# A change to a kernel

A Trainium2 kernel in raw Bass. Each change is traced through the code before it is run; then its result is given, and at the end why.

## The kernel

This version passes the check below. Parts that the changes do not touch are left out, as marked.

~~~python
from contextlib import ExitStack
import concourse.bass as bass
from concourse import mybir
F32 = mybir.dt.float32
F32R = mybir.dt.float32r
BF16 = mybir.dt.bfloat16
I32 = mybir.dt.int32
U32 = mybir.dt.uint32
ALU = mybir.AluOpType
ACT = mybir.ActivationFunctionType
AX = mybir.AxisListType
P = 128
BANK = 512
MASKED = -1e30
LN_EPS = 1e-5
class Shapes:
    def __init__(self, x, w_k, w_g, w_1):
        self.T, self.D = x.shape[1], x.shape[2]
        self.H, self.DH = w_k.shape[0], w_k.shape[1]
        self.NT = self.T // P
        self.NC = self.T // BANK
        self.TPC = BANK // P
        self.PAIRS = self.H * self.DH // P
# ... lines 24 to 30 stand in the diff
    pool.affine_select(out=tile, in_=tile, compare_op=ALU.not_equal, fill=1.0, base=0,
                       pattern=[[-1, P]], channel_multiplier=1).then_inc(ready, 1)
RING = 5
TURNED = 4
def attention_plan(PAIRS, NT, NC, TPC):
    STEPS = NT // 2
    ROWS = 4 * STEPS
    def row(u):
# ... lines 39 to 67 left out
    for q, (p, j) in enumerate(everything):
# ... lines 69 to 76 left out
        last = ("act", "exp", p, 4 * j + 3, n - 1)
# ... lines 78 to 113 left out
    for s, (_, after) in steps.items():
# ... lines 115 to 119 left out
    ended, running, banks, turns, last, now = set(), [], [], [None, None], None, 0.0
# ... lines 121 to 154 left out
def attention(nc, shp, keep, x_in, w_k, w_q, w_v, w_o, fetch):
    T, D, DH, NT, NC, TPC, PAIRS = shp.T, shp.D, shp.DH, shp.NT, shp.NC, shp.TPC, shp.PAIRS
    x, ident = keep["x"], keep["ident"]
    SCALE = float(DH) ** -0.5
    STEPS = NT // 2
    order, row, chunks, width, turned, fixer, run_of = attention_plan(PAIRS, NT, NC, TPC)
# ... lines 161 to 175 left out
    with ExitStack() as ctx:
        def sb(name, shape, dt=F32):
            return ctx.enter_context(nc.sbuf_tensor("at_" + name, shape, dt))
        sems = []
        def sem(name):
            sems.append(nc.alloc_semaphore("at_" + name))
            return sems[-1]
        ps = [ctx.enter_context(nc.psum_tensor(f"at_ps{i}", [P, BANK], F32)) for i in range(8)]
# ... lines 184 to 189 left out
        xnT = sb("xnT", [D, T])
# ... lines 191 to 199 left out
        xn = prob[1][2][:, 0:NT * D].rearrange("p (t d) -> p t d", d=D)
# ... lines 201 to 210 left out
        s_stat, s_aggr, s_std, s_rstd, s_xn = (sem(n) for n in ("s_stat", "s_aggr", "s_std", "s_rstd", "s_xn"))
# ... lines 212 to 215 left out
        s_low, s_gap, s_factor, s_part, s_total, s_rinv = (sem(n) for n in ("s_low", "s_gap", "s_factor", "s_part", "s_total", "s_rinv"))
        s_scale, s_fix = sem("s_scale"), {e: sem("s_fix_" + e) for e in ("pool", "dve")}
        s_turn = [sem(f"s_turn{h}") for h in range(2)]
        s_probT = [sem(f"s_probT{h}") for h in range(2)]
        s_value, s_zT, s_o, s_add, s_add2 = sem("s_value"), sem("s_zT"), sem("s_o"), sem("s_add"), sem("s_add2")
        N_SET = 4 * PAIRS // TPC + NC
        with nc.Block() as block:
            @block.sync
            def _(sp):
                sp.dma_start(x[:, :, :], x_in[0].rearrange("(t p) d -> p t d", p=P)).then_inc(s_xin, 16)
                for i, (n, w) in enumerate((("q", w_q), ("k", w_k), ("v", w_v))):
                    sp.dma_start(wnat[n], w.rearrange("h f d -> (h f) d").rearrange("(a p) d -> p a d", p=P)).then_inc(s_win[i], 16)
                sp.dma_start(wnat_o, w_o).then_inc(s_win[3], 16)
                for _, p, c in order["sp"]:
                    cols = slice(c * BANK, (c + 1) * BANK)
                    sp.wait_ge(s_lo, count_of["dve", "low", p, c, 1])
# ... lines 232 to 239 stand in the diff
                make_identity(pool, identb[:, :], s_c1, s_const)
                pool.memset(maskb[:, :], 0.0).then_inc(s_c2, 1)
                pool.wait_ge(s_c2, 1)
                pool.affine_select(out=maskb[:, :], in_=maskb[:, :], compare_op=ALU.is_ge, fill=MASKED, base=0,
                                   pattern=[[-1, P]], channel_multiplier=1).then_inc(s_const, 1)
                for it in order["pool"]:
                    kind, p, j = it[:3]
                    n, k, q = chunks(j), j % 2, STEPS * p + j
                    if kind == "gap":
                        pool.wait_ge(s_low, count_of["dve", "peak", p, j])
                        pool.tensor_tensor(gap[:, k, :, 0:n], low[:, k, :].unsqueeze(2).to_broadcast([P, 4, n]), nmax[:, k, :, 0:n],
                                           ALU.subtract).then_inc(s_gap, 1)
# ... lines 252 to 412 left out
            def _(pe):
# ... lines 414 to 440 left out
                for it in order["pe"]:
# ... lines 442 to 484 left out
                    elif kind == "out":
# ... lines 486 to 489 left out
                        for i in range(2):
                            last = pe.matmul(ring[use_of[it] % RING][:, i * D:(i + 1) * D], zT[q % 2][:, i * P:(i + 1) * P], wo[:, p, :],
# ... lines 492 to 498 left out
                    elif kind == "vproject":
                        m = it[2]
                        free_bank(it)
                        for b in range(TPC):
                            t = m * TPC + b
                            last = pe.matmul(ring[use_of[it] % RING][:, b * P:(b + 1) * P], xnT[:, t * P:(t + 1) * P], wT["v"][:, p, :],
# ... lines 505 to 508 left out
def layernorm_steps(keep, shp, stats, mv, rstd, s_stat, s_aggr, s_std, s_rstd):
# ... lines 510 to 519 left out
    def on_scalar(act):
        act.wait_ge(s_aggr, shp.NT)
        act.activation(rstd[:, :], mv[:, :, 1], ACT.Sqrt, bias=keep["eps"][:, 0:1]).then_inc(s_std, 1)
    return on_vector, on_scalar
def skewed(eng, tiles, ring, offsets, emit):
    deepest = max(offsets.values())
    head = -(-(deepest + ring) // ring) * ring
    def peeled(steps):
        for n in steps:
            for stage, off in offsets.items():
                if 0 <= n - off < tiles:
                    emit(stage, 0, n - off)
    peeled(range(head))
    with eng.Fori(head // ring, tiles // ring) as turn:
        for phase in range(ring):
            for stage, off in offsets.items():
                emit(stage, turn, phase - off)
# ... lines 537 to 549 stand in the diff
        sems = []
        def sem(name):
            sems.append(nc.alloc_semaphore(tag + name))
            return sems[-1]
        ps = [ctx.enter_context(nc.psum_tensor(f"{tag}ps{i}", [P, BANK], F32)) for i in range(8)]
        stats, rstd, mv = sb("stats", [P, NT, 6]), sb("rstd", [P, NT]), keep["mv"]
# ... lines 556 to 632 stand in the diff
                def link(ins):
                    links[0] += 1
                    ins.then_inc(s_chain, 1)
                    dve.wait_ge(s_chain, links[0])
                def gate_weights(c):
                    if c == 0:
                        dve.wait_ge(s_wg, 16)
                        link(dve.tensor_tensor(wg2[:, :], wg[:, :], wg[:, :], ALU.mult))
                        dve.tensor_reduce(wgs[:, :], wg2[:, :], AX.X, ALU.add).then_inc(s_wgsq, 1)
                    elif c == 1:
                        dve.wait_ge(s_wgr, 1)
                        link(dve.tensor_scalar(wgr[:, :], wgr[:, :], 1e-4, None, ALU.max))
                        link(dve.reciprocal(wgr[:, :], wgr[:, :]))
                        dve.tensor_scalar(wgn[:, :], wg[:, :], wgr[:, 0:1], None, ALU.mult).then_inc(s_wgn, 1)
                    elif c == 2:
                        dve.wait_ge(s_wgTp, 1)
                        dve.tensor_copy(wredT[:, :], gateT_ps[:, 0:D])
                        dve.tensor_copy(wgnT[:, :], gateT_ps[:, D:D + E]).then_inc(s_wgT, 1)
                    else:
# ... lines 652 to 728 stand in the diff
            def _(act):
                for c in range(NC):
                    if not has_stats:
# ... lines 732 to 804 stand in the diff
    D, NT = shp.D, shp.NT
    HL, DL = shp.HL, D // shp.HL
    VX = HL * (DL + 1)
    OUTER = D * (DL + 1)
    EPS = 1e-6
    U = 2
    x, ident = keep["x"], keep["ident"]
    with ExitStack() as ctx:
        def sb(name, shape, dt=F32):
            return ctx.enter_context(nc.sbuf_tensor("li_" + name, shape, dt))
# ... lines 815 to 817 left out
        def sem(name):
            sems.append(nc.alloc_semaphore("li_" + name))
            return sems[-1]
        sums_ps = ctx.enter_context(nc.psum_tensor("li_sums", [P, 3 * BANK], F32))
        xT_ps, z_ps, qT_ps, st_ps, y_ps = (ctx.enter_context(nc.psum_tensor("li_" + n, [P, BANK], F32))
# ... lines 823 to 833 left out
        xn, xT = pair("xn", [P, D]), pair("xT", [D, P])
        neg, ex = pair("neg", [P, 2 * D]), pair("ex", [P, 2 * D])
# ... lines 836 to 839 left out
        den, o, oT = sb("den", [P, HL]), pair("o", [P, HL, DL]), pair("oT", [P, P])
        s_in, s_bias, s_bout = sem("s_in"), sem("s_bias"), sem("s_bout")
        s_c, s_const, s_init = sem("s_c"), sem("s_const"), sem("s_init")
        s_stat, s_aggr, s_std, s_rstd = sem("s_stat"), sem("s_aggr"), sem("s_std"), sem("s_rstd")
        s_wTp, s_wT, s_dcopy = sem("s_wTp"), sem("s_wT"), sem("s_dcopy")
        s_xn, s_xTp, s_xT, s_z, s_neg, s_ex, s_v, s_qk = (sem(n) for n in ("s_xn", "s_xTp", "s_xT", "s_z", "s_neg", "s_ex", "s_v", "s_qk"))
        s_outer, s_sums, s_prod, s_delta, s_fresh, s_state, s_inter = (
            sem(n) for n in ("s_outer", "s_sums", "s_prod", "s_delta", "s_fresh", "s_state", "s_inter"))
        s_qTp, s_qT, s_own, s_tot, s_den, s_rden, s_o, s_oTp, s_oT, s_out, s_xb, s_x = (
# ... lines 849 to 852 left out
        with nc.Block() as block:
# ... lines 854 to 877 left out
                def emit(stage, turn, c):
                    t, k = U * turn + c, c % U
                    if stage == "bias":
                        pool.wait_ge(s_xn, t + 1)
                        rows = x[:, bass.ds(t, 1), :].rearrange("p a d -> p (a d)")
                        pool.tensor_tensor(rows, rows, bo_all[:, :], ALU.add).then_inc(s_xb, 1)
                    elif stage == "state":
                        pool.wait_ge(s_dcopy, t + 1)
                        pool.tensor_tensor(fresh[k][:, :], mine[k][:, :], block_mask[:, :, :].rearrange("p h e -> p (h e)"), ALU.mult).then_inc(s_fresh, 1)
                        pool.wait_ge(s_fresh, t + 1)
                        if not first(turn, c):
                            pool.wait_ge(s_state, t)
                        pool.tensor_tensor(state[k][:, :], state[1 - k][:, :], fresh[k][:, :], ALU.add).then_inc(s_state, 1)
                    else:
                        pool.wait_ge(s_qk, t + 1)
                        pool.wait_ge(s_v, t + 1)
                        kk = qk[k][:, D:2 * D].rearrange("p (h d) -> p h d", d=DL).unsqueeze(3).to_broadcast([P, HL, DL, DL + 1])
                        vv = v1[k][:, :, :].unsqueeze(2).to_broadcast([P, HL, DL, DL + 1])
                        pool.tensor_tensor(outer[k][:, :, :, :], kk, vv, ALU.mult).then_inc(s_outer, 1)
# ... lines 897 to 940 left out
                def emit(stage, turn, c):
                    t, k = U * turn + c, c % U
                    if stage == "qT":
                        act.wait_ge(s_qTp, t + 1)
                        act.activation(qT[k][:, :], qT_ps[:, 0:P], ACT.Copy).then_inc(s_qT, 1)
                    elif stage == "delta":
                        act.wait_ge(s_delta, t + 1)
                        act.activation(mine[k][:, :], delta, ACT.Copy).then_inc(s_dcopy, 1)
                    elif stage == "xT":
                        act.wait_ge(s_xTp, t + 1)
                        act.activation(xT[k][:, :], xT_ps[:, 0:P], ACT.Copy).then_inc(s_xT, 1)
                    elif stage == "z":
                        act.wait_ge(s_z, t + 1)
                        act.activation(neg[k][:, :], z_ps[:, 0:2 * D], ACT.Relu, scale=-1.0).then_inc(s_neg, 1)
                        act.activation(v1[k][:, :, 0:DL], z_ps[:, 2 * D:3 * D].rearrange("p (h e) -> p h e", e=DL), ACT.Copy).then_inc(s_v, 1)
                        act.wait_ge(s_neg, t + 1)
                        act.activation(ex[k][:, :], neg[k][:, :], ACT.Exp, scale=-1.0).then_inc(s_ex, 1)
                    else:
                        act.wait_ge(s_oTp, t + 1)
                        act.activation(oT[k][:, :], oT_ps, ACT.Copy).then_inc(s_oT, 1)
                skewed(act, NT, U, {"qT": 2, "z": 1, "xT": 0, "delta": 2, "oT": 4}, emit)
            @block.tensor
            def _(pe):
# ... lines 964 to 970 left out
                def emit(stage, turn, c):
# ... lines 972 to 980 left out
                    elif stage == "sums":
# ... lines 982 to 988 left out
                        flat = outer[k][:, :, :, :].rearrange("p h d e -> p (h d e)")
                        for a in range(0, OUTER, BANK):
                            b = min(a + BANK, OUTER)
                            last = pe.matmul(sums_ps[:, a:b], upto[:, :], flat[:, a:b], start=True, stop=True)
# ... lines 993 to 997 left out
                    elif stage == "xT":
# ... lines 999 to 1001 left out
                        pe.transpose(xT_ps[:, 0:P], xn[k][:, :], ident[:, :]).then_inc(s_xTp, 1)
                    elif stage == "z":
# ... lines 1004 to 1007 left out
                        pe.matmul(z_ps[:, 0:3 * D], xT[k][:, :], wT[:, 0:3, :].rearrange("p a f -> p (a f)"), start=True, stop=False)
                        pe.matmul(z_ps[:, 0:3 * D], ones[:, :], b_row[:, :], start=False, stop=True).then_inc(s_z, 1)
                    else:
                        pe.wait_ge(s_o, t + 1)
                        if not first(turn, c):
                            pe.wait_ge(s_x, t)
                        pe.transpose(oT_ps, o[k][:, :, :].rearrange("p h e -> p (h e)"), ident[:, :]).then_inc(s_oTp, 1)
                skewed(pe, NT, U, {"y": 5, "qT": 2, "z": 1, "xT": 0, "sums": 2, "oT": 4}, emit)
# ... lines 1016 to 1025 stand in the diff
            dve.memset(keep["eps"][:, :], LN_EPS)
# ... lines 1027 to 1037 stand in the diff
            pool.iota(keep["prio"][:, :, :], pattern=[[0, NT], [-1, E]], base=E, channel_multiplier=0,
# ... lines 1039 to 1056 stand in the diff
                         f_w2[:, f * P:(f + 1) * P, :].rearrange("e p d -> p e d")).then_inc(keep["s_wall"], 16)
# ... lines 1058 to 1080 stand in the diff
        for n in ("s_z", "s_c", "s_scratch", "s_wall"):
            keep[n] = ctx.enter_context(nc.semaphore(n))
        fetch = prepare(nc, shp, keep, f_w1, f_b1, f_w2, f_b2, scratch_in)
        attention(nc, shp, keep, a_x, w_k, w_q, w_v, w_o, fetch)
        ffn(nc, shp, keep, "f0_", f_wred, f_wg, scratch_in[0], scratch_out[0], True)
        linear_attention(nc, shp, keep, b_wqkv, b_bqkv, b_wout, b_bout)
        ffn(nc, shp, keep, "f1_", f_wred, f_wg, scratch_in[1], scratch_out[1], False, out[0])
_INS = ['L0_attn_a_x', 'L0_attn_a_W_K', 'L0_attn_a_W_Q', 'L0_attn_a_W_V', 'L0_attn_a_W_O',
        'L0_attn_b_w_qkv', 'L0_attn_b_b_qkv', 'L0_attn_b_w_out', 'L0_attn_b_b_out',
        'L0_ffn_w_red', 'L0_ffn_wg', 'L0_ffn_w1', 'L0_ffn_b1', 'L0_ffn_w2', 'L0_ffn_b2']
_OUTS = [((1, 2048, 128), 'float32')]
def kernel(**inputs):
# ... lines 1093 to 1102 left out
    for i, (shape, dtype) in enumerate(_OUTS):
# ... lines 1104 to 1107 left out
    got = tuple(r.results[0][f"out_{i}_dram"] for i in range(len(_OUTS)))
    return got[0]
~~~

## The check

Each version is built for the chip and then run in the instruction-level simulator with its race detector on. The run must end, and the outputs must be finite and agree with the reference within bounds. A version can fail by a data race, a semaphore race, a deadlock, NaN or inf, wrong values, a read of memory that it has not written, or a refusal by the build. The simulator fills memory that was never written with NaN and refuses most reads of bytes that still belong to an earlier tile. The race detector takes semaphore waits and drains, with what follows from them, as order. Queue order serves between TensorE's matmuls and transposes, except in the row-tile case below; on another engine it does not order a compute instruction's write after an earlier compute instruction's read, whatever the distance. It also counts as data races, when nothing orders them, two engines on one PSUM bank and 32-partition quadrant, reads included; two matmuls from different row tiles of one tiling mode into one bank and quadrant; and two Pool instructions in which different Q7 cores both read or both write the same 16 partitions, the cores being counted from each operand's start partition. A wait on an engine's compute instruction covers its earlier compute instructions. Most reads of SBUF or PSUM bytes last written under another tensor's name are refused, padding included.

## Change 1, to the kernel above

~~~diff
--- before.py
+++ after.py
@@ -24,7 +24,7 @@
         self.HL = 16
         self.E, self.GD = w_g.shape
         self.FCH = w_1.shape[2] // P
-        self.SLOTS = -(-(self.NT + self.E - 1) // 4) * 4
+        self.SLOTS = self.NT + self.E - 1
 def make_identity(pool, tile, done, ready):
     pool.memset(tile, 0.0).then_inc(done, 1)
     pool.wait_ge(done, 1)
@@ -232,8 +232,8 @@
                     for h in range(2):
                         here, there = slice(DH * h, DH * (h + 1)), slice(DH * (1 - h), DH * (2 - h))
                         sp.dma_start(q_parts[h][there, :, cols].bitcast(F32), q_parts[h][here, :, cols].bitcast(F32)).then_inc(s_second[c], 16)
-                    if p == 0 and c == NC - 1:
-                        fetch(sp)
+                    if c == NC - 1:
+                        fetch(sp, p)
             @block.gpsimd
             def _(pool):
                 make_identity(pool, ident[:, :], s_c0, s_const)
@@ -537,13 +537,14 @@
     peeled(range(tiles, tiles + deepest))
 def static_tile(turn, c):
     return c if isinstance(turn, int) else None
-def ffn(nc, shp, keep, tag, w_red, w_g, scratch_in, scratch_out, has_stats, out=None):
+def ffn(nc, shp, keep, tag, w_red, w_g, scratch_in, scratch_out, has_stats, out=None, beside=None):
     T, D, NT, NC, TPC = shp.T, shp.D, shp.NT, shp.NC, shp.TPC
     E, GD, FCH, SLOTS = shp.E, shp.GD, shp.FCH, shp.SLOTS
-    x, ident, wall = keep["x"], keep["ident"], keep["wall"]
+    x, ident, wall, gate = keep["x"], keep["ident"], keep["wall"], keep["gate"]
     W1, W2, B1, B2 = keep["wall_cols"]
     WCOLS = keep["wall"].shape[2]
-    U = 4
+    U, LOADED = 4, 8
+    make_gate = has_stats
     with ExitStack() as ctx:
         def sb(name, shape, dt=F32):
             return ctx.enter_context(nc.sbuf_tensor(tag + name, shape, dt))
@@ -556,77 +557,88 @@
         xn, xnT = sb("xn", [P, NT, D + 1]), sb("xnT", [D, T])
         wred, wg = sb("wred", [D, GD]), sb("wg", [E, GD])
         wg2, wgs, wgr, wgn, wgnT = sb("wg2", [E, GD]), sb("wgs", [E, 1]), sb("wgr", [E, 1]), sb("wgn", [E, GD]), sb("wgnT", [GD, E])
-        wredT, gate = sb("wredT", [GD, D]), sb("gate", [D, E])
+        wredT = sb("wredT", [GD, D])
         lmax, sub, ex = sb("lmax", [P, NT]), sb("sub", [P, NT, E]), sb("ex", [P, NT, E])
         prio, best = sb("prio", [P, NT, E]), sb("best", [P, NT])
-        onehot = sb("onehot", [P, E, NT], BF16)
+        onehot = sb("onehot", [P, NC, E, TPC], BF16)
         den, score = sb("den", [P, NT]), sb("score", [P, NT])
-        cnt, incl, excl = sb("cnt", [P, E, NT]), sb("incl", [P, E, NT]), sb("excl", [P, E, NT])
-        over, tiles, ends, starts = sb("over", [P, E, NT]), sb("tiles", [P, E]), sb("ends", [P, E]), sb("starts", [P, E])
-        place, pos, pos_u = sb("place", [P, E, NT]), sb("pos", [P, NT]), sb("pos_u", [P, NT], U32)
-        passed, slot_f, slot_e = sb("passed", [1, SLOTS, E]), sb("slot_f", [1, SLOTS]), sb("slot_e", [1, SLOTS], I32)
-        xs = [sb(f"xs{k}", [P, D + 1]) for k in range(U)]
+        over, tiles, ends, gain = sb("over", [P, E, NT]), sb("tiles", [P, E]), sb("ends", [P, E]), sb("gain", [P, E])
+        place, pos, pos_u = sb("place", [P, NC, E, TPC]), sb("pos", [P, NT]), sb("pos_u", [P, NT], U32)
+        passed, moved = sb("passed", [1, SLOTS, E]), sb("moved", [1, SLOTS, E])
+        slot_f, slot_e = sb("slot_f", [1, SLOTS]), sb("slot_e", [1, SLOTS], I32)
+        row_f, slot_row = sb("row_f", [1, SLOTS]), sb("slot_row", [1, SLOTS], I32)
+        xs = [sb(f"xs{k}", [P, D + 1]) for k in range(LOADED)]
         xsT = [sb(f"xsT{k}", [D, P]) for k in range(U)]
         wfix = [sb(f"wfix{k}", [P, WCOLS]) for k in range(U)]
         hT = [sb(f"hT{k}", [P, FCH, P]) for k in range(U)]
         ys = [sb(f"ys{k}", [P, D]) for k in range(U)]
-        token, back = ([sb(f"{n}{k}", [P, 1], U32) for k in range(U)] for n in ("token", "back"))
+        back = [sb(f"back{k}", [P, 1], U32) for k in range(U)]
         got = sb("got", [P, NT, D])
         s_stat, s_aggr, s_std, s_rstd = sem("s_stat"), sem("s_aggr"), sem("s_std"), sem("s_rstd")
         s_gin, s_xn, s_xnTp, s_xnT = sem("s_gin"), sem("s_xn"), sem("s_xnTp"), sem("s_xnT")
         s_wg, s_wgsq, s_wgn, s_wgTp, s_wgT = sem("s_wg"), sem("s_wgsq"), sem("s_wgn"), sem("s_wgTp"), sem("s_wgT")
         s_gateP, s_gate, s_lg, s_sub, s_ex = sem("s_gateP"), sem("s_gate"), sem("s_lg"), sem("s_sub"), sem("s_ex")
         s_hot, s_rank, s_chain, s_pos, s_slot = sem("s_hot"), sem("s_rank"), sem("s_chain"), sem("s_pos"), sem("s_slot")
-        s_ids, s_ready, s_scat, s_wgr, s_sum, s_out = sem("s_ids"), sem("s_ready"), sem("s_scat"), sem("s_wgr"), sem("s_sum"), sem("s_out")
-        s_xs = [sem(f"s_xs{k}") for k in range(U)]
+        s_ids, s_scat, s_wgr, s_sum, s_out = sem("s_ids"), sem("s_scat"), sem("s_wgr"), sem("s_sum"), sem("s_out")
+        s_xs = [sem(f"s_xs{k}") for k in range(LOADED)]
         s_xsTp, s_xsT, s_w, s_h, s_gelu, s_y, s_ys = (sem(n) for n in ("s_xsTp", "s_xsT", "s_w", "s_h", "s_gelu", "s_y", "s_ys"))
         s_store = [sem(f"s_store{k}") for k in range(U)]
         s_got = [sem(f"s_got{c}") for c in range(NC)]
-        lg_ps, rank_ps = ps[6], ps[7]
-        lg = lg_ps[:, 0:NT * E].rearrange("p (t e) -> p t e", e=E)
-        gateT_ps, gate_ps = ps[5][0:GD, 0:D + E], ps[4][:, 0:E]
-        rank = rank_ps[:, 0:E * NT].rearrange("p (e t) -> p e t", t=NT)
-        count = rank_ps[:, E * NT:2 * E * NT].rearrange("p (e t) -> p e t", t=NT)
-        def by_tile(ap):
-            return ap.rearrange("p e t -> p t e")
+        gateT_ps, gate_ps = ps[4][0:GD, 0:D + E], ps[5][:, 0:E]
+        def logits(c):
+            return ps[2 + c % 2][:, 0:TPC * E].rearrange("p (t e) -> p t e", e=E)
+        def ranks(c):
+            return ps[6 + c % 2][:, 0:E * (TPC + 1)].rearrange("p (e t) -> p e t", t=TPC + 1)
+        def in_turn(offsets, emit):
+            for n in range(SLOTS + max(offsets.values())):
+                for stage, off in offsets.items():
+                    if 0 <= n - off < SLOTS:
+                        emit(stage, n - off, (n - off) % U)
+        def tiles_of(c):
+            return range(TPC * c, TPC * (c + 1))
         with nc.Block() as block:
             @block.sync
             def _(sp):
-                sp.dma_start(wred[:, :], w_red).then_inc(s_gin, 16)
-                sp.dma_start(wg[:, :], w_g).then_inc(s_wg, 16)
+                if make_gate:
+                    sp.dma_start(wred[:, :], w_red).then_inc(s_gin, 16)
+                    sp.dma_start(wg[:, :], w_g).then_inc(s_wg, 16)
+                if beside:
+                    beside["sync"](sp)
+                sp.wait_ge(s_slot, 2)
                 sp.wait_ge(s_scat, 16 * NT)
-                def emit(stage, turn, c):
-                    s, k = U * turn + c, c % U
-                    if static_tile(turn, c) is None or c >= U:
-                        sp.wait_ge(s_xsT, s - U + 1)
-                    sp.dma_start(xs[k][:, :], scratch_in[bass.ds(s * P, P), :]).then_inc(s_xs[k], 16)
-                skewed(sp, SLOTS, U, {"load": 0}, emit)
+                for s in range(SLOTS):
+                    k = s % LOADED
+                    if s >= LOADED:
+                        sp.wait_ge(s_ys, s - LOADED + 1)
+                    row = sp.value_load(slot_row[0:1, s:s + 1], min_val=0, max_val=E * T + (E - 2) * P)
+                    sp.dma_start(xs[k][:, :], scratch_in[bass.ds(row, P), :]).then_inc(s_xs[k], 16)
                 for k in range(U):
-                    sp.wait_ge(s_store[k], 16 * (SLOTS // U))
-                by_chunk = [ap.rearrange("(c t p) d -> c p t d", p=P, t=TPC) for ap in [scratch_out[0:T, :]] + ([] if out is None else [out])]
+                    sp.wait_ge(s_store[k], 16 * len(range(k, SLOTS, U)))
+                rows = scratch_out[SLOTS * P:SLOTS * P + T, :].rearrange("(c t p) d -> c p t d", p=P, t=TPC)
                 for c in range(NC):
-                    sp.dma_start(got[:, c * TPC:(c + 1) * TPC, :], by_chunk[0][c]).then_inc(s_got[c], 16)
+                    sp.dma_start(got[:, TPC * c:TPC * (c + 1), :], rows[c]).then_inc(s_got[c], 16)
                 if out is not None:
+                    rows = out.rearrange("(c t p) d -> c p t d", p=P, t=TPC)
                     for c in range(NC):
                         sp.wait_ge(s_sum, c + 1)
-                        sp.dma_start(by_chunk[1][c], x[:, c * TPC:(c + 1) * TPC, :]).then_inc(s_out, 16)
+                        sp.dma_start(rows[c], x[:, TPC * c:TPC * (c + 1), :]).then_inc(s_out, 16)
                     sp.wait_ge(s_out, 16 * NC)
             @block.gpsimd
             def _(pool):
-                pool.iota(xn[:, :, D:D + 1].bitcast(U32), pattern=[[P, NT], [0, 1]], base=0, channel_multiplier=1).then_inc(s_ids, 1)
+                pool.iota(xn[:, :, D:D + 1].bitcast(U32), pattern=[[P, NT], [0, 1]], base=SLOTS * P, channel_multiplier=1).then_inc(s_ids, 1)
+                if beside:
+                    beside["gpsimd"](pool)
                 pool.wait_ge(s_ids, 1)
-                pool.wait_ge(keep["s_scratch"], 64)
-                pool.wait_ge(s_pos, 1)
+                pool.wait_ge(keep["s_scratch"], keep["scratch_ready"])
                 for t in range(NT):
+                    pool.wait_ge(s_pos, t // TPC + 1)
                     pool.indirect_dma_start(scratch_in[:, :], bass.IndirectOffsetOnAxis(ap=pos_u[:, t:t + 1], axis=0),
                                             xn[:, t, :], None).then_inc(s_scat, 16)
-                def emit(stage, turn, c):
-                    s, k = U * turn + c, c % U
+                for s in range(SLOTS):
+                    k = s % U
                     pool.wait_ge(s_ys, s + 1)
-                    pool.sem_inc(s_ready, 1)
                     pool.indirect_dma_start(scratch_out[:, :], bass.IndirectOffsetOnAxis(ap=back[k][:, :], axis=0),
                                             ys[k][:, :], None).then_inc(s_store[k], 16)
-                skewed(pool, SLOTS, U, {"store": 0}, emit)
             @block.vector
             def _(dve):
                 links = [0]
@@ -652,77 +664,97 @@
                         dve.wait_ge(s_gateP, 1)
                         dve.tensor_copy(gate[:, :], gate_ps).then_inc(s_gate, 1)
                 def statistics(c):
-                    rows = range(c * TPC, (c + 1) * TPC)
-                    for t in rows:
+                    for t in tiles_of(c):
                         dve.bn_stats(stats[:, t, :], x[:, t, :]).then_inc(s_stat, 1)
-                    for t in rows:
+                    for t in tiles_of(c):
                         dve.wait_ge(s_stat, t + 1)
                         dve.bn_aggr(mv[:, t, :], stats[:, t, :]).then_inc(s_aggr, 1)
-                if not has_stats:
-                    statistics(0)
-                for c in range(NC):
-                    if not has_stats and c + 1 < NC:
-                        statistics(c + 1)
-                    rows = slice(c * TPC, (c + 1) * TPC)
+                def norm(c):
+                    rows = slice(TPC * c, TPC * (c + 1))
                     dve.wait_ge(s_std, c + 1)
                     dve.reciprocal(rstd[:, rows], rstd[:, rows]).then_inc(s_rstd, 1)
                     dve.wait_ge(s_rstd, c + 1)
-                    for t in range(c * TPC, (c + 1) * TPC):
+                    for t in tiles_of(c):
                         dve.tensor_scalar(xn[:, t, 0:D], x[:, t, :], mv[:, t, 0:1], rstd[:, t:t + 1],
                                           ALU.subtract, ALU.mult).then_inc(s_xn, 1)
-                    gate_weights(c)
-                dve.wait_ge(s_lg, 1)
-                link(dve.tensor_reduce(lmax[:, :], lg, AX.X, ALU.max))
-                dve.tensor_tensor(sub[:, :, :], lg, lmax[:, :].unsqueeze(2).to_broadcast([P, NT, E]), ALU.subtract).then_inc(s_sub, 1)
-                dve.wait_ge(s_sub, 1)
-                link(dve.scalar_tensor_tensor(prio[:, :, :], sub[:, :, :], 0.0, keep["prio"][:, :, :], ALU.is_ge, ALU.mult))
-                link(dve.tensor_reduce(best[:, :], prio[:, :, :], AX.X, ALU.max))
-                dve.tensor_tensor(by_tile(onehot[:, :, :]), prio[:, :, :], best[:, :].unsqueeze(2).to_broadcast([P, NT, E]),
-                                  ALU.is_equal).then_inc(s_hot, 1)
-                dve.wait_ge(s_ex, 1)
-                link(dve.tensor_reduce(den[:, :], ex[:, :, :], AX.X, ALU.add))
-                link(dve.reciprocal(score[:, :], den[:, :]))
-                dve.wait_ge(s_rank, 1)
-                link(dve.tensor_copy(cnt[:, :, :], count))
-                flat = [a[:, :, :].rearrange("p e t -> p (e t)") for a in (incl, keep["restart"], cnt)]
-                link(dve.tensor_tensor_scan(flat[0], flat[1], flat[2], 0.0, ALU.mult, ALU.add))
-                dve.tensor_tensor(excl[:, :, :], incl[:, :, :], cnt[:, :, :], ALU.subtract)
-                link(dve.tensor_tensor(over[:, :, :], incl[:, :, NT - 1:NT].to_broadcast([P, E, NT]), keep["full"][:, :, :], ALU.is_gt))
+                def choose(c):
+                    rows = slice(TPC * c, TPC * (c + 1))
+                    dve.wait_ge(s_lg, c + 1)
+                    link(dve.tensor_reduce(lmax[:, rows], logits(c), AX.X, ALU.max))
+                    dve.tensor_tensor(sub[:, rows, :], logits(c), lmax[:, rows].unsqueeze(2).to_broadcast([P, TPC, E]),
+                                      ALU.subtract).then_inc(s_sub, 1)
+                    dve.wait_ge(s_sub, c + 1)
+                    link(dve.scalar_tensor_tensor(prio[:, rows, :], sub[:, rows, :], 0.0, keep["prio"][:, rows, :], ALU.is_ge, ALU.mult))
+                    link(dve.tensor_reduce(best[:, rows], prio[:, rows, :], AX.X, ALU.max))
+                    dve.tensor_tensor(onehot[:, c, :, :].rearrange("p e t -> p t e"), prio[:, rows, :],
+                                      best[:, rows].unsqueeze(2).to_broadcast([P, TPC, E]), ALU.is_equal).then_inc(s_hot, 1)
+                def find_place(c):
+                    dve.wait_ge(s_rank, c + 1)
+                    link(dve.tensor_tensor(place[:, c, :, :], ranks(c)[:, :, 0:TPC], onehot[:, c, :, :], ALU.mult))
+                    rows = slice(TPC * c, TPC * (c + 1))
+                    link(dve.tensor_reduce(pos[:, rows], place[:, c, :, :].rearrange("p e t -> p t e"), AX.X, ALU.add))
+                    dve.tensor_copy(pos_u[:, rows], pos[:, rows]).then_inc(s_pos, 1)
+                if not has_stats:
+                    statistics(0)
+                    statistics(1)
+                for c in range(NC):
+                    norm(c)
+                    if make_gate:
+                        gate_weights(c)
+                    else:
+                        if c >= 1:
+                            choose(c - 1)
+                        if c + 2 < NC:
+                            statistics(c + 2)
+                        if c >= 1:
+                            find_place(c - 1)
+                if make_gate:
+                    choose(0)
+                    for c in range(1, NC):
+                        choose(c)
+                        find_place(c - 1)
+                else:
+                    choose(NC - 1)
+                find_place(NC - 1)
+                count = ranks(NC - 1)[:, :, TPC:TPC + 1]
+                link(dve.tensor_tensor(over[:, :, :], count.to_broadcast([P, E, NT]), keep["full"][:, :, :], ALU.is_gt))
                 link(dve.tensor_reduce(tiles[:, :], over[:, :, :], AX.X, ALU.add))
                 link(dve.tensor_tensor_scan(ends[:, :], keep["ones8"][:, :], tiles[:, :], 0.0, ALU.mult, ALU.add))
-                link(dve.tensor_tensor(starts[:, :], ends[:, :], tiles[:, :], ALU.subtract))
-                link(dve.scalar_tensor_tensor(place[:, :, :], starts[:, :].unsqueeze(2).to_broadcast([P, E, NT]), float(P), excl[:, :, :],
-                                              ALU.mult, ALU.add))
-                link(dve.tensor_tensor(place[:, :, :], rank, place[:, :, :], ALU.add))
-                link(dve.tensor_tensor(place[:, :, :], place[:, :, :], onehot[:, :, :], ALU.mult))
-                link(dve.tensor_reduce(pos[:, :], by_tile(place[:, :, :]), AX.X, ALU.add))
-                dve.tensor_copy(pos_u[:, :], pos[:, :]).then_inc(s_pos, 1)
+                dve.tensor_scalar(gain[:, :], tiles[:, :], -float(P), float(T), ALU.mult, ALU.add)
                 link(dve.tensor_tensor(passed[:, :, :], keep["slots"][:, :, :], ends[0:1, :].unsqueeze(1).to_broadcast([1, SLOTS, E]), ALU.is_ge))
+                link(dve.tensor_tensor(moved[:, :, :], passed[:, :, :], gain[0:1, :].unsqueeze(1).to_broadcast([1, SLOTS, E]), ALU.mult))
+                link(dve.tensor_reduce(row_f[:, :], moved[:, :, :], AX.X, ALU.add))
+                dve.scalar_tensor_tensor(slot_row[:, :], keep["slots"][:, :, 0], float(P), row_f[:, :], ALU.mult, ALU.add).then_inc(s_slot, 1)
                 link(dve.tensor_reduce(slot_f[:, :], passed[:, :, :], AX.X, ALU.add))
                 dve.tensor_scalar(slot_e[:, :], slot_f[:, :], float(E - 1), None, ALU.min).then_inc(s_slot, 1)
+                dve.wait_ge(s_ex, NC)
+                link(dve.tensor_reduce(den[:, :], ex[:, :, :], AX.X, ALU.add))
+                dve.reciprocal(score[:, :], den[:, :])
+                if beside:
+                    beside["vector"](dve)
                 dve.wait_ge(keep["s_wall"], 16 * (2 * FCH + 2))
-                dve.wait_ge(s_slot, 1)
-                def emit(stage, turn, c):
-                    s, k = U * turn + c, c % U
+                dve.wait_ge(s_slot, 2)
+                def emit(stage, s, k):
                     if stage == "weights":
-                        if static_tile(turn, c) is None or c >= U:
+                        if s >= U:
                             dve.wait_ge(s_ys, s - U + 1)
-                        e = dve.value_load(slot_e[0:1, bass.ds(s, 1)], min_val=0, max_val=E - 1)
+                        e = dve.value_load(slot_e[0:1, s:s + 1], min_val=0, max_val=E - 1)
                         dve.tensor_copy(wfix[k][:, :], wall[:, bass.ds(e, 1), :].rearrange("p a n -> p (a n)")).then_inc(s_w, 1)
                     elif stage == "xT":
                         dve.wait_ge(s_xsTp, s + 1)
-                        dve.tensor_copy(token[k][:, :], xs[k][:, D:D + 1].bitcast(U32))
-                        dve.tensor_copy(xsT[k][:, :], ps[c % 2][:, 0:P]).then_inc(s_xsT, 1)
+                        if s >= U:
+                            dve.wait_ge(s_h, s - U + 1)
+                        dve.tensor_copy(xsT[k][:, :], ps[s % 2][:, 0:P]).then_inc(s_xsT, 1)
                     else:
                         dve.wait_ge(s_y, s + 1)
-                        if static_tile(turn, c) is None or c >= U:
-                            dve.wait_ge(s_store[k], 16 * (turn + c // U))
-                        dve.tensor_copy(back[k][:, :], token[k][:, :])
-                        dve.tensor_tensor(ys[k][:, :], ps[4 + c % 2][:, 0:D], wfix[k][:, B2], ALU.add).then_inc(s_ys, 1)
-                skewed(dve, SLOTS, U, {"xT": 1, "weights": 0, "y": 3}, emit)
+                        if s >= U:
+                            dve.wait_ge(s_store[k], 16 * (s // U))
+                        dve.tensor_tensor(back[k][:, :], xs[s % LOADED][:, D:D + 1].bitcast(U32), keep["unused"][:, s:s + 1], ALU.max)
+                        dve.tensor_tensor(ys[k][:, :], ps[4 + s % 2][:, 0:D], wfix[k][:, B2], ALU.add).then_inc(s_ys, 1)
+                in_turn({"xT": 1, "weights": 0, "y": 3}, emit)
                 for c in range(NC):
                     dve.wait_ge(s_got[c], 16)
-                    for t in range(c * TPC, (c + 1) * TPC):
+                    for t in tiles_of(c):
                         last = dve.scalar_tensor_tensor(x[:, t, :], got[:, t, :], score[:, t:t + 1], x[:, t, :], ALU.mult, ALU.add)
                     last.then_inc(s_sum, 1)
             @block.scalar
@@ -732,73 +764,110 @@
                         act.wait_ge(s_aggr, (c + 1) * TPC)
                     rows = slice(c * TPC, (c + 1) * TPC)
                     act.activation(rstd[:, rows], mv[:, rows, 1], ACT.Sqrt, bias=keep["eps"][:, 0:1]).then_inc(s_std, 1)
-                    if c == 1:
+                    if make_gate and c == 1:
                         act.wait_ge(s_wgsq, 1)
                         act.activation(wgr[:, :], wgs[:, :], ACT.Sqrt).then_inc(s_wgr, 1)
+                    if not make_gate and c:
+                        act.wait_ge(s_xnTp, c)
+                        act.activation(xnT[:, (c - 1) * BANK:c * BANK], ps[(c - 1) % 2][:, :], ACT.Copy).then_inc(s_xnT, 1)
+                for c in range(0 if make_gate else NC - 1, NC):
+                    act.wait_ge(s_xnTp, c + 1)
+                    act.activation(xnT[:, c * BANK:(c + 1) * BANK], ps[c % 2][:, :], ACT.Copy).then_inc(s_xnT, 1)
                 for c in range(NC):
-                    act.wait_ge(s_xnTp, c + 1)
-                    act.activation(xnT[:, c * BANK:(c + 1) * BANK], ps[c][:, :], ACT.Copy).then_inc(s_xnT, 1)
-                act.wait_ge(s_sub, 1)
-                act.activation(ex[:, :, :], sub[:, :, :], ACT.Exp).then_inc(s_ex, 1)
-                def emit(stage, turn, c):
-                    s, k = U * turn + c, c % U
+                    act.wait_ge(s_sub, c + 1)
+                    act.activation(ex[:, TPC * c:TPC * (c + 1), :], sub[:, TPC * c:TPC * (c + 1), :], ACT.Exp).then_inc(s_ex, 1)
+                if beside:
+                    beside["scalar"](act, ps[4])
+                def emit(stage, s, k):
                     act.wait_ge(s_w, s + 1)
                     act.wait_ge(s_h, s + 1)
+                    if s >= U:
+                        act.wait_ge(s_y, s - U + 1)
                     for f in range(FCH):
-                        last = act.activation(hT[k][:, f, :], ps[2 + c % 2][:, f * P:(f + 1) * P], ACT.Gelu,
+                        last = act.activation(hT[k][:, f, :], ps[2 + s % 2][:, f * P:(f + 1) * P], ACT.Gelu,
                                               bias=wfix[k][:, B1.start + f:B1.start + f + 1])
                     last.then_inc(s_gelu, 1)
-                skewed(act, SLOTS, U, {"gelu": 2}, emit)
+                in_turn({"gelu": 2}, emit)
             @block.tensor
             def _(pe):
-                for t in range(NT):
-                    pe.wait_ge(s_xn, t + 1)
-                    last = pe.transpose(ps[t // TPC][:, t % TPC * P:(t % TPC + 1) * P], xn[:, t, 0:D], ident[:, :])
-                    if t % TPC == TPC - 1:
-                        last.then_inc(s_xnTp, 1)
-                    if t == 2 * TPC - 1:
-                        pe.wait_ge(s_gin, 16)
-                        pe.transpose(gateT_ps[:, 0:D], wred[:, :], ident[:, :])
-                        pe.wait_ge(s_wgn, 1)
-                        pe.transpose(gateT_ps[:, D:D + E], wgn[:, :], ident[0:E, 0:E]).then_inc(s_wgTp, 1)
-                    elif t == 3 * TPC - 1:
-                        pe.wait_ge(s_wgT, 1)
-                        pe.matmul(gate_ps, wredT[:, :], wgnT[:, :], start=True, stop=True).then_inc(s_gateP, 1)
-                pe.wait_ge(s_gate, 1)
-                for t in range(NT):
-                    pe.wait_ge(s_xnT, t // TPC + 1)
-                    last = pe.matmul(lg[:, t, :], xnT[:, t * P:(t + 1) * P], gate[:, :], start=True, stop=True)
-                last.then_inc(s_lg, 1)
-                pe.wait_ge(s_hot, 1)
-                hot = onehot[:, :, :].rearrange("p e t -> p (e t)")
-                pe.matmul(rank_ps[:, 0:E * NT], keep["before"][:, :], hot, start=True, stop=True)
-                pe.matmul(rank_ps[:, E * NT:2 * E * NT], keep["all"][:, :], hot, start=True, stop=True).then_inc(s_rank, 1)
-                def emit(stage, turn, c):
-                    s, k = U * turn + c, c % U
-                    first = static_tile(turn, c) is not None and c < 2
+                def turn(c):
+                    if c >= 2:
+                        pe.wait_ge(s_xnT, c - 1)
+                    for t in tiles_of(c):
+                        pe.wait_ge(s_xn, t + 1)
+                        last = pe.transpose(ps[c % 2][:, t % TPC * P:(t % TPC + 1) * P], xn[:, t, 0:D], ident[:, :])
+                    last.then_inc(s_xnTp, 1)
+                def score_experts(c):
+                    pe.wait_ge(s_xnT, c + 1)
+                    if c >= 2:
+                        pe.wait_ge(s_sub, c - 1)
+                    for t in tiles_of(c):
+                        last = pe.matmul(logits(c)[:, t % TPC, :], xnT[:, t * P:(t + 1) * P], gate[:, :], start=True, stop=True)
+                    last.then_inc(s_lg, 1)
+                def rank(c):
+                    pe.wait_ge(s_hot, c + 1)
+                    if c >= 2:
+                        pe.wait_ge(s_pos, c - 1)
+                    pe.matmul(ranks(c), keep["all"][0:1, :], keep["region"][:, :, :], start=True, stop=False)
+                    for d in range(c):
+                        for t in range(TPC):
+                            pe.matmul(ranks(c), keep["all"][:, :], onehot[:, d, :, t:t + 1].to_broadcast([P, E, TPC + 1]), start=False, stop=False)
+                    for t in range(TPC):
+                        pe.matmul(ranks(c)[:, :, t:t + 1], keep["before"][:, :], onehot[:, c, :, t:t + 1], start=False, stop=False)
+                        last = pe.matmul(ranks(c)[:, :, t + 1:TPC + 1], keep["all"][:, :], onehot[:, c, :, t:t + 1].to_broadcast([P, E, TPC - t]),
+                                         start=False, stop=t == TPC - 1)
+                    last.then_inc(s_rank, 1)
+                turn(0)
+                if make_gate:
+                    pe.wait_ge(s_gin, 16)
+                    pe.transpose(gateT_ps[:, 0:D], wred[:, :], ident[:, :])
+                    pe.wait_ge(s_wgn, 1)
+                    pe.transpose(gateT_ps[:, D:D + E], wgn[:, :], ident[0:E, 0:E]).then_inc(s_wgTp, 1)
+                    turn(1)
+                    pe.wait_ge(s_wgT, 1)
+                    pe.matmul(gate_ps, wredT[:, :], wgnT[:, :], start=True, stop=True).then_inc(s_gateP, 1)
+                    turn(2)
+                    turn(3)
+                    pe.wait_ge(s_gate, 1)
+                    for c in range(NC):
+                        score_experts(c)
+                        if c:
+                            rank(c - 1)
+                else:
+                    for c in range(1, NC):
+                        turn(c)
+                        score_experts(c - 1)
+                        if c >= 2:
+                            rank(c - 2)
+                    score_experts(NC - 1)
+                    rank(NC - 2)
+                rank(NC - 1)
+                if beside:
+                    pe.wait_ge(beside["tensor"](pe, ps[4]), 1)
+                def emit(stage, s, k):
                     if stage == "xT":
-                        pe.wait_ge(s_xs[k], 16 * (turn + c // U + 1))
-                        if not first:
+                        pe.wait_ge(s_xs[s % LOADED], 16 * (s // LOADED + 1))
+                        if s >= 2:
                             pe.wait_ge(s_xsT, s - 1)
-                        pe.transpose(ps[c % 2][:, 0:P], xs[k][:, 0:D], ident[:, :]).then_inc(s_xsTp, 1)
+                        pe.transpose(ps[s % 2][:, 0:P], xs[s % LOADED][:, 0:D], ident[:, :]).then_inc(s_xsTp, 1)
                     elif stage == "h":
                         pe.wait_ge(s_xsT, s + 1)
                         pe.wait_ge(s_w, s + 1)
-                        if not first:
+                        if s >= 2:
                             pe.wait_ge(s_gelu, s - 1)
                         for f in range(FCH):
-                            last = pe.matmul(ps[2 + c % 2][:, f * P:(f + 1) * P], wfix[k][:, f * P:(f + 1) * P], xsT[k][:, :],
+                            last = pe.matmul(ps[2 + s % 2][:, f * P:(f + 1) * P], wfix[k][:, f * P:(f + 1) * P], xsT[k][:, :],
                                              start=True, stop=True)
                         last.then_inc(s_h, 1)
                     else:
                         pe.wait_ge(s_gelu, s + 1)
-                        if not first:
+                        if s >= 2:
                             pe.wait_ge(s_ys, s - 1)
                         for f in range(FCH):
-                            last = pe.matmul(ps[4 + c % 2][:, 0:D], hT[k][:, f, :], wfix[k][:, W2.start + f * D:W2.start + (f + 1) * D],
+                            last = pe.matmul(ps[4 + s % 2][:, 0:D], hT[k][:, f, :], wfix[k][:, W2.start + f * D:W2.start + (f + 1) * D],
                                              start=f == 0, stop=f == FCH - 1)
                         last.then_inc(s_y, 1)
-                skewed(pe, SLOTS, U, {"xT": 1, "h": 2, "y": 3}, emit)
+                in_turn({"xT": 1, "h": 2, "y": 3}, emit)
         nc.clear_and_free_semaphores(sems)
         nc.all_engine_barrier()
 def linear_attention(nc, shp, keep, w_qkv, b_qkv, w_out, b_out):
@@ -1016,10 +1085,11 @@
         nc.clear_and_free_semaphores(sems)
         nc.all_engine_barrier()
 def prepare(nc, shp, keep, f_w1, f_b1, f_w2, f_b2, scratch_ins):
-    E, FCH, D, NT, SLOTS = shp.E, shp.FCH, shp.D, shp.NT, shp.SLOTS
+    E, FCH, D, NT, SLOTS, TPC = shp.E, shp.FCH, shp.D, shp.NT, shp.SLOTS, shp.TPC
     W1, W2, B1, B2 = keep["wall_cols"]
     wall = keep["wall"]
     s_z, s_c = keep["s_z"], keep["s_c"]
+    PIECES = shp.PAIRS - 2
     with nc.Block() as block:
         @block.vector
         def _(dve):
@@ -1027,11 +1097,11 @@
             dve.memset(keep["zeros"][:, :], 0.0).then_inc(s_z, 1)
             dve.memset(keep["ones8"][:, :], 1.0)
             dve.memset(keep["all"][:, :], 1.0)
-            dve.wait_ge(s_c, 1)
-            dve.tensor_scalar(keep["restart"][:, :, :], keep["restart"][:, :, :], 1.0, None, ALU.min)
+            dve.wait_ge(s_c, 2)
+            dve.tensor_copy(keep["region"][:, :, :], keep["region_f"][:, :, :])
         @block.gpsimd
         def _(pool):
-            pool.iota(keep["restart"][:, :, :], pattern=[[0, E], [1, NT]], base=0, channel_multiplier=0,
+            pool.iota(keep["region_f"][:, :, :], pattern=[[shp.T, E], [0, TPC + 1]], base=0, channel_multiplier=0,
                       allow_small_or_imprecise_dtypes=True).then_inc(s_c, 1)
             pool.iota(keep["full"][:, :, :], pattern=[[0, E], [P, NT]], base=0, channel_multiplier=0,
                       allow_small_or_imprecise_dtypes=True)
@@ -1039,18 +1109,23 @@
                       allow_small_or_imprecise_dtypes=True)
             pool.iota(keep["slots"][:, :, :], pattern=[[1, SLOTS], [0, E]], base=0, channel_multiplier=0,
                       allow_small_or_imprecise_dtypes=True)
-            pool.iota(keep["unused"][:, :], pattern=[[P, SLOTS]], base=shp.T, channel_multiplier=1).then_inc(s_z, 1)
+            pool.iota(keep["unused"][:, :], pattern=[[P, SLOTS]], base=0, channel_multiplier=1)
+            pool.wait_ge(s_c, 1)
+            pool.memset(keep["region_f"][:, :, TPC:TPC + 1], 0.0).then_inc(s_c, 1)
             pool.memset(keep["before"][:, :], 1.0).then_inc(s_c, 1)
-            pool.wait_ge(s_c, 2)
+            pool.wait_ge(s_c, 3)
             pool.affine_select(out=keep["before"][:, :], in_=keep["before"][:, :], compare_op=ALU.is_gt, fill=0.0, base=0,
                                pattern=[[1, P]], channel_multiplier=-1)
-    def fetch(sp):
-        sp.wait_ge(s_z, 2)
-        for scratch in scratch_ins:
-            rows = scratch.rearrange("(s p) d -> p s d", p=P)
-            sp.dma_start(rows[:, :, 0:D], keep["zeros"][:, :].unsqueeze(1).to_broadcast([P, SLOTS, D])).then_inc(keep["s_scratch"], 16)
-            sp.dma_start(rows[:, :, D:D + 1], keep["unused"][:, :].bitcast(F32).unsqueeze(2),
-                         allow_slow_non_contiguous=True).then_inc(keep["s_scratch"], 16)
+    def fetch(sp, p):
+        if 1 <= p <= PIECES:
+            sp.wait_ge(s_z, 1)
+            for scratch in scratch_ins:
+                rows = scratch.rearrange("(s p) d -> p s d", p=P)
+                n = rows.shape[1]
+                a, b = n * (p - 1) // PIECES, n * p // PIECES
+                sp.dma_start(rows[:, a:b, :], keep["zeros"][:, :].unsqueeze(1).to_broadcast([P, b - a, D + 1])).then_inc(keep["s_scratch"], 16)
+        if p:
+            return
         sp.dma_start(wall[:, :, W1], f_w1.rearrange("e d f -> d e f")).then_inc(keep["s_wall"], 16)
         for f in range(FCH):
             sp.dma_start(wall[:, :, W2.start + f * D:W2.start + (f + 1) * D],
@@ -1058,23 +1133,24 @@
             sp.dma_start(wall[:, :, B1.start + f:B1.start + f + 1],
                          f_b1[:, f * P:(f + 1) * P].rearrange("e (p a) -> p e a", a=1), allow_slow_non_contiguous=True).then_inc(keep["s_wall"], 16)
         sp.dma_start(wall[:, :, B2], f_b2.unsqueeze(0).to_broadcast([P, E, D])).then_inc(keep["s_wall"], 16)
+    keep["scratch_ready"] = 16 * 2 * PIECES
     return fetch
 def bass_hybrid_layers(nc, a_x, w_k, w_q, w_v, w_o, b_wqkv, b_bqkv, b_wout, b_bout,
                        f_wred, f_wg, f_w1, f_b1, f_w2, f_b2, out):
     shp = Shapes(a_x, w_k, f_wg, f_w1)
     NT, D, E = shp.NT, shp.D, shp.E
     hid = shp.FCH * P
-    scratch_in = [nc.dram_tensor(f"slots_in{i}", (shp.SLOTS * P, D + 1), F32).ap() for i in range(2)]
+    scratch_in = [nc.dram_tensor(f"slots_in{i}", (shp.E * shp.T + (shp.E - 1) * P, D + 1), F32).ap() for i in range(2)]
     scratch_out = [nc.dram_tensor(f"slots_out{i}", (shp.T + shp.SLOTS * P, D), F32).ap() for i in range(2)]
     with ExitStack() as ctx:
         def sb(name, shape, dt=F32):
             return ctx.enter_context(nc.sbuf_tensor(name, shape, dt))
         keep = {
-            "x": sb("x", [P, NT, D]), "ident": sb("ident", [P, P]), "eps": sb("eps", [P, 1]), "zeros": sb("zeros", [P, D]),
+            "x": sb("x", [P, NT, D]), "ident": sb("ident", [P, P]), "eps": sb("eps", [P, 1]), "zeros": sb("zeros", [P, D + 1]), "gate": sb("gate", [D, E]),
             "wall": sb("wall", [P, E, 2 * hid + shp.FCH + D]),
             "wall_cols": (slice(0, hid), slice(hid, 2 * hid), slice(2 * hid, 2 * hid + shp.FCH),
                           slice(2 * hid + shp.FCH, 2 * hid + shp.FCH + D)),
-            "restart": sb("restart", [P, E, NT]), "full": sb("full", [P, E, NT]), "prio": sb("prio", [P, NT, E]),
+            "region": sb("region", [1, E, shp.TPC + 1], BF16), "region_f": sb("region_f", [1, E, shp.TPC + 1]), "full": sb("full", [P, E, NT]), "prio": sb("prio", [P, NT, E]),
             "slots": sb("slots", [1, shp.SLOTS, E]), "unused": sb("unused", [P, shp.SLOTS], U32), "mv": sb("mv", [P, NT, 2]), "ones8": sb("ones8", [P, E]),
             "before": sb("before", [P, P], BF16), "all": sb("all", [P, P], BF16),
         }
~~~

### Trace

1. Hunks in order.
- `Shapes`: `SLOTS` goes from 24 to `NT + E - 1` (23 with NT=16 and E=8).
- Attention's SP loop: `fetch(sp, p)` is called at c = NC-1 of every pair.
- `ffn` setup: `gate` moves to `keep`; `xs` and `s_xs` grow to 8; `token` and `s_ready` go; `onehot` and `place` are laid out per chunk; `logits(c)` uses banks 2/3, `ranks(c)` banks 6/7, gate work banks 4/5.
- SP and Pool: loads take their row from `slot_row`; output tokens sit at `SLOTS*P`.
- DVE: `norm`, `choose`, `find_place` per chunk, with two schedules chosen by `make_gate`.
- ACT and PE: per-chunk copies, scores and ranks, with two schedules.
- `prepare`: `region`, a new `s_c` count, zeroing in `PIECES`.
- Top level: larger `scratch_in`, new `keep` entries.

2. Row arithmetic. Token position is `e*T` plus its rank. For slot s the row is `s*P` plus the sum over passed experts of `T - tiles*P`, which equals `e*T + (s - starts)*P`. With all 8 passed, s=22 and 16 tiles, the row is 16384 + 6*128 = 17152, which is `max_val`; the 128 rows end at 17280, the new `scratch_in` height (135*128). It fits.

3. Does padding collide with tokens in `scratch_out`? Padding carries token 0, so `ALU.max` with `unused` gives p + 128s, at most 2943. Real tokens start at 2944. They are unique, and exact in fp32. SP reads `scratch_out[SLOTS*P:SLOTS*P + T]`, which matches.

4. Zeroing. `fetch` posts 16 per scratch per piece, and the Pool waits for `16 * 2 * PIECES`, the full sum, so a partial count cannot pass it. `zeros` is [P, D+1] and its memset posts `s_z`. The value of PAIRS and the contents of `order["sp"]` are not printed. In `prepare`, the DVE waits `s_c` at 2: the iota and the region memset come first on Pool, and a wait on a later Pool instruction covers its earlier ones. `region` values e*2048 are exact in bf16.

5. Rank matmuls. The first, with K=1 and `start=True`, covers all 40 columns of the bank; the later ones accumulate. Column t gets region, earlier chunks, earlier tiles of the chunk and `before`; column 4 gets the running total with region 0. `count` comes from chunk 3, column 4. The PSUM page's one-bank limit and its single `first_mm` per group are both kept. In `find_place` and `over` only one DVE input lies in PSUM.

6. First call, f0, has `has_stats` True, so `make_gate` is True. DVE: norm 0..3 with gate weights. PE: turn 0, gate transposes, turn 1, gate matmul, turn 2 (`s_xnT`>=1), turn 3 (`s_xnT`>=2). ACT issues all four square roots, with the wgr one after c=1, then the copies; it needs `s_wgsq`, which DVE posts at c=0. Then PE runs score 0, score 1, rank 0, score 2, rank 1, score 3, rank 2, rank 3. DVE runs choose 0, choose 1, find 0, choose 2, find 1, choose 3, find 2, find 3. Rank 2 needs `s_pos`>=1, from find 0, which needs only rank 0. This schedule advances.

7. Bank reuse in f0's slot loop. ps[0]/ps[1]: PE passed `s_xnT`>=4 in score 3. ps[2]/ps[3]: `s_hot`>=4 in rank 3 follows the last `sub`. ps[4]/ps[5]: `s_wgT` and `s_gate` were waited on. In the loop, xs[s%8] waits `s_ys`>=s-7, which covers the `back` read; hT waits `s_y`>=s-3; xsT waits `s_h`>=s-3; back and ys wait `s_store[k]`>=16*(s//4). SP's final wait counts `len(range(k, SLOTS, U))`: 6, 6, 6, 5. These match 23 slots.

8. Second call, f1: `has_stats` False, so the other schedules run. The DVE in program order:
- `statistics(0)`, `statistics(1)`.
- c=0: `norm(0)` (`s_xn` reaches 4), `statistics(2)`.
- c=1: `norm(1)` (`s_xn` reaches 8), `choose(0)`, `statistics(3)`, `find_place(0)`.
- c=2: `norm(2)` (`s_xn` 9..12), and so on.

9. PE for f1: `turn(0)`; then `for c in range(1, NC): turn(c); score_experts(c - 1); if c >= 2: rank(c - 2)`.
- c=1: `turn(1)`, `score_experts(0)`, no rank.
- c=2: `turn(2)`, `score_experts(1)`, then `rank(0)`.

10. Can the two meet at chunk 0? ACT at c=1 has `s_aggr`>=8, posts `s_std`=2, waits `s_xnTp`>=1, and copies chunk 0. PE's `turn(1)` gets `s_xn`=8, and `score_experts(0)` posts `s_lg`=1. DVE's `choose(0)` completes and posts `s_hot`=1. `statistics(3)` completes. Then `find_place(0)` begins with `dve.wait_ge(s_rank, 0 + 1)`.

11. Who posts `s_rank`=1? Only `rank(0)`, whose `last.then_inc(s_rank, 1)` follows `turn(2)` in PE's stream. `turn(2)` passes `s_xnT`>=1, then for t=8 runs `pe.wait_ge(s_xn, 9)`. `s_xn` stands at 8, and the ninth increment is in `norm(2)`, behind `find_place(0)` on DVE. DVE waits for PE's `rank(0)`; PE waits for DVE's `norm(2)`.

12. Could either queue step past its wait? A wait blocks that engine's own stream. The PE's reordering, per the Trainium skill's TensorE page, only pulls weight loads ahead; matmuls stay in program order. No other engine increments `s_xn` or `s_rank`. ACT can supply `s_std`=3 but cannot release DVE. The cycle holds on every schedule and for any input.

13. Remaining places. `reciprocal(score)` loses its link, yet its reader follows `s_got`, reached through `s_ys`, the stores and SP's load. `gain` is unlinked, but the next linked `passed` waits behind it. SBUF totals cannot be formed from the printed lines.

14. Weighing: the printed lines of f0 show no fault, and f1 stops for certain at its second DVE trip, with DVE on `s_rank`>=1 and PE on `s_xn`>=9. An earlier build refusal or race is only a residual possibility. The forecast is a deadlock in the second FFN.

Verdict before the run: it deadlocks (chance of passing: 3 in 100).

### Result

The version deadlocked.

~~~text
DeadlockException: Deadlock detected!
simulate(): machine quiescent with 59 timeline(s) still parked — deadlock:
  core 0 I-19150: parked on SemWait { wait: SyncWait { sync_type: semaphore, id: 126, ant_name: Some("f1_s_slot"), wait_mode: sem_ge_imm, wait_value: Some(2), wait_reg: None }, receive_overhead_ns: 0 }
  core 0 I-19512: parked on SemWait { wait: SyncWait { sync_type: semaphore, id: 125, ant_name: Some("f1_s_pos"), wait_mode: sem_ge_imm, wait_value: Some(1), wait_reg: None }, receive_overhead_ns: 8 }
  core 0 I-19741: parked on SemWait { wait: SyncWait { sync_type: semaphore, id: 123, ant_name: Some("f1_s_rank"), wait_mode: sem_ge_imm, wait_value: Some(1), wait_reg: None }, receive_overhead_ns: 7 }
[cut]
~~~

## Trying a fix

Step 11 found this fault: `f1_s_rank` parked at 1 is `find_place(0)`. `f1_s_pos` at 1 (scatter) and `f1_s_slot` at 2 (loads) wait behind it. Delaying `find_place` one chunk on DVE matches PE's existing `rank(c - 2)` lag, so PE's order stays.

~~~diff
--- before.py
+++ after.py
@@ -707,6 +707,6 @@
                         if c + 2 < NC:
                             statistics(c + 2)
-                        if c >= 1:
-                            find_place(c - 1)
+                        if c >= 2:
+                            find_place(c - 2)
                 if make_gate:
                     choose(0)
@@ -716,4 +716,5 @@
                 else:
                     choose(NC - 1)
+                    find_place(NC - 2)
                 find_place(NC - 1)
                 count = ranks(NC - 1)[:, :, TPC:TPC + 1]
~~~

At trip c the DVE now runs `norm(c)`, `choose(c - 1)`, `find_place(c - 2)`, and PE needs nothing later for `rank(c - 2)`. Find order stays 0, 1, 2, 3, so `s_pos` counts hold; `rank(2)` needs find 0 and `rank(3)` find 1, both done inside the loop. No memory is added. The remaining risk is a race or wrong value in f1's later code that the deadlock hid; f0 shares most of that code. Chance of passing: 86 in 100.

The patched version passed the check.

The run confirms that `f1_` now passes the chunk phase and its slot loop, with outputs within bounds; the patched version was not run on a chip. The patch cures the fault and drops no wait. `find_place(0)` and its `s_pos` post now follow `norm(2)` and `choose(1)`. With PE's order they could not have come before `norm(2)`, since `rank(0)` stands behind `turn(2)`; only the place after `choose(1)` is more than the fault asks for. Issuing `rank(c - 1)` right after `score_experts(c - 1)` on PE is another place to mend (not run).

## Why change 1 failed

The rule is in the code's waits: an increment that stands behind a wait in its own stream cannot help to release that wait. The architecture page of the Trainium skill gives each engine its own stream, synchronized only through semaphores. Before the change, DVE finished every chunk's norm before it waited for a score or a rank, so the transposes on PE never depended on work behind such a wait. A chip would hang too (not run).

The trace in hindsight. Steps 9 to 11 decided it, and they hold. The failing run's message shows only the DVE half and what waits behind it; the PE half rests on the code, and the pass of the patched version, which moves only `find_place`, bears it out. All the parks shown are on `f1_` semaphores, which agrees with step 6 that `f0_` advances. E=8, on which the numbers in steps 1 to 3, 5 and 7 rest, is an assumption, since the shape of `w_g` is not printed; the cycle does not turn on it. Step 4 rests on `order["sp"]` and PAIRS, which it says are not printed. The failing run said nothing about the slot loop of `f1_`; the patched version ran through it and passed.

To carry over. When a phase is split into chunks that pass between engines, write out every stream for every flag value and check that no wait stands ahead of work that another engine needs, directly or through a third, before that semaphore can be posted.
